# A change to a kernel

A Trainium2 kernel in raw Bass. Each change is traced through the code before it is run; then its result is given, and at the end why.

## The inputs

From the reference program:

~~~python
kernel_name = 'mk_macaron_d2_jaxref_r8_4b9b11'
~~~

The reference program's inputs, by name, type and shape:

~~~text
L0_attn_x: float32 [8, 512, 128]
L0_attn_ln1_g: float32 [128]
L0_attn_ln1_b: float32 [128]
L0_attn_ln2_g: float32 [128]
L0_attn_ln2_b: float32 [128]
L0_attn_Wq: float32 [128, 128]
L0_attn_bq: float32 [128]
L0_attn_Wk: float32 [128, 128]
L0_attn_bk: float32 [128]
L0_attn_Wv: float32 [128, 128]
L0_attn_bv: float32 [128]
L0_attn_Wi: float32 [128, 1]
L0_attn_bi: float32 [1]
L0_attn_Wf: float32 [128, 1]
L0_attn_bf: float32 [1]
L0_attn_Wo: float32 [128, 128]
L0_attn_bo: float32 [128]
L0_attn_W1: float32 [128, 384]
L0_attn_b1: float32 [384]
L0_attn_W2: float32 [384, 128]
L0_attn_b2: float32 [128]
L0_ffn_norm_w: float32 [128]
L0_ffn_w1: float32 [512, 128]
L0_ffn_w3: float32 [512, 128]
L0_ffn_w2: float32 [128, 512]
L0_ffn_gate_w: float32 [8, 128]
L0_ffn_a1: float32 [8, 16, 128]
L0_ffn_b1: float32 [8, 512, 16]
L0_ffn_a3: float32 [8, 16, 128]
L0_ffn_b3: float32 [8, 512, 16]
L0_ffn_a2: float32 [8, 16, 512]
L0_ffn_b2: float32 [8, 128, 16]
L1_attn_Wk: float32 [128, 128]
L1_attn_Wq: float32 [128, 128]
L1_attn_Wv: float32 [128, 128]
L1_attn_Wa: float32 [128, 128]
L1_attn_Wb: float32 [128, 128]
L1_ffn_centroids: float32 [8, 128]
L1_ffn_ln_g: float32 [8, 128]
L1_ffn_ln_b: float32 [8, 128]
L1_ffn_w1: float32 [8, 128, 512]
L1_ffn_b1: float32 [8, 512]
L1_ffn_w2: float32 [8, 512, 128]
L1_ffn_b2: float32 [8, 128]
~~~

## The kernel

This version passes the check below. Parts that the changes do not touch are left out, as marked.

~~~python
from contextlib import ExitStack
import numpy as np
import concourse.bass as bass
from concourse import mybir
F32 = mybir.dt.float32
F32R = mybir.dt.float32r
BF16 = mybir.dt.bfloat16
I32 = mybir.dt.int32
ALU = mybir.AluOpType
ACT = mybir.ActivationFunctionType
AX = mybir.AxisListType.X
P = 128
T = 4
# ... lines 14 to 19 left out
EPS_LN, EPS_RMS, EPS_DEN = 1e-5, 1e-6, 1e-6
# ... lines 21 to 27 left out
A_COL, MEAN_COL, ALPHA_COL, ID_COL, W = P, P + 1, P + 2, P + 3, P + 4
# ... lines 29 to 33 left out
    def __init__(self, sem, k=1):
        self.sem, self.k = sem, k
    def __call__(self, g, n=None):
        return self.sem, max(g * self.k + (self.k if n is None else n), 0)
def lane(n, count):
    return n if 0 <= n < count else None
class Slot:
    def __init__(self, m):
        self.m = m
        self.stat, self.pre, self.main, self.tail = (lane(m + n, MAINS) for n in (2, 1, 0, -1))
        self.a_stat, self.a_pre, self.a_gate, self.a_norm, self.a_up, self.a_down = (lane(m - n, NCH) for n in range(1, 7))
        self.r_stat, self.r_pre, self.r_sort = (lane(m - n, NCH) for n in (9, 10, 11))
SLOTS = [Slot(m) for m in range(-2, MAINS + 3)]
def build(nc, d, out):
    with ExitStack() as ctx:
        def sb(name, shape, dt=F32):
            return ctx.enter_context(nc.sbuf_tensor(name, shape, dt))
        def sem(name, per_item=1):
            return Sem(ctx.enter_context(nc.semaphore(name)), per_item)
        def tok(ap):
            return ap.rearrange("p (t d) -> p t d", t=T)
        def fl(ap):
            return ap.rearrange("p t d -> p (t d)")
        def rows(t):
            return slice(t * P, (t + 1) * P)
        bank = [ctx.enter_context(nc.psum_tensor(f"bank{i}", [P, S], F32)) for i in range(8)]
        x = sb("x", [P, NCH * T, P])
        ident = sb("ident", [P, P]); ident_bf = sb("ident_bf", [P, P], BF16)
        neghalf = sb("neghalf", [P, 2 * T])
        pri = sb("pri", [P, T, E])
        w2 = sb("w2", [P, J, P]); a2 = sb("a2", [P, J, P]); b2 = sb("b2", [P, P])
        gate = sb("gate", [P, E]); normw = sb("normw", [P, 1])
        vecs = sb("vecs", [P, 8]); bif = sb("bif", [P, 2]); half = sb("half", [P, 3]); wif = sb("wif", [P, 2])
        wi_b = sb("wi_b", [P, P]); wf_b = sb("wf_b", [P, P])
        wv = sb("wv", [P, P]); wo = sb("wo", [P, P])
        wm1 = sb("wm1", [P, JM * P]); bm1 = sb("bm1", [P, JM]); wm2 = sb("wm2", [P, JM, P])
        wk_l1 = sb("wk_l1", [P, P]); wq_l1 = sb("wq_l1", [P, P]); wv_l1 = sb("wv_l1", [P, P])
        waT = sb("waT", [P, P]); wbT = sb("wbT", [P, P])
        wak = sb("wak", [P, P]); gmat = sb("gmat", [P, P]); wuT = sb("wuT", [P, P])
# ... lines 73 to 78 stand in the diff
        oh = [sb(f"oh{i}", [P, T, E, R], BF16) for i in range(2)]
        mT = [[sb(f"mT{i}{k}", [P, S]) for k in range(2)] for i in range(2)]
        mdT = sb("mdT", [P, S])
        wT = [[sb(f"wT{i}{k}", [P, S]) for k in range(2)] for i in range(2)]
        ua, ud = [sb(f"ua{k}", [P, S]) for k in range(2)], [sb(f"ud{k}", [P, S]) for k in range(2)]
        sil = [sb(f"sil{i}", [P, S]) for i in range(2)]
        act_ = [[sb(f"act{s}{j}", [P, S]) for j in range(J)] for s in range(2)]
        gsum = [sb(f"gsum{i}", [P, S]) for i in range(2)]
        r1 = sb("r1", [P, S]); r2 = sb("r2", [P, S]); oT = sb("oT", [P, S])
        w1, w3, b1, b3 = act_[0]
        a1, a3 = act_[1][0][:, 0:P], act_[1][0][:, P:2 * P]
        stats_a = sb("stats_a", [P, T, 6]); part_a = sb("part_a", [P, 4, T])
        mv_a = [sb(f"mv_a{i}", [P, T]) for i in range(2)]; sc_a = [sb(f"sc_a{i}", [P, 4, T]) for i in range(2)]
        nb_a = [sb(f"nb_a{i}", [P, 2, T]) for i in range(2)]
        yn_a = sb("yn_a", [P, T, P]); ys = [sb(f"ys{i}", [P, T, P]) for i in range(2)]
        hT = sb("hT", [P, S])
        gi = sb("gi", [P, S]); gf = sb("gf", [P, S]); go = sb("go", [P, S])
        iv = sb("iv", [P, S]); num = sb("num", [P, S]); den = sb("den", [P, S]); oaT = sb("oaT", [P, S])
        denc = sb("denc", [P, 2, T])
        z, h2, h2T = sb("z", [P, T, P]), sb("h2", [P, T, P]), sb("h2T", [P, S])
        msq = [sb(f"msq{j}", [P, S]) for j in range(JM)]; moT = sb("moT", [P, S])
        stats_z = sb("stats_z", [P, T, 6]); part_z = sb("part_z", [P, 4, T])
        mv_z = sb("mv_z", [P, T]); sc_z = sb("sc_z", [P, 2, T]); nb_z = sb("nb_z", [P, T])
        lower = sb("lower", [P, P]); lower_bf = sb("lower_bf", [P, P], BF16); ones_bf = sb("ones_bf", [P, P], BF16); ones = sb("ones", [P, 1])
        token_i = sb("token_i", [P, NCH * T], I32); token = sb("token", [P, NCH * T])
        region = sb("region", [P, E]); one8 = sb("one8", [P, E]); tile_i = sb("tile_i", [P, MORE], I32)
        tile_no = sb("tile_no", [P, MORE]); place_i = sb("place_i", [P, QT], I32); place = sb("place", [P, QT])
        stats_r = sb("stats_r", [P, T, 6]); part_r = sb("part_r", [P, 4, T])
        mv_r = [sb(f"mv_r{i}", [P, T]) for i in range(2)]; sc_r = [sb(f"sc_r{i}", [P, 4, T]) for i in range(2)]
        nb_r = sb("nb_r", [P, T])
        yw4 = sb("yw", [P, 4, T, W]); yw = [yw4[:, i, :, :] for i in range(4)]
        zrow = yw4[:, :, :, :].rearrange("p i t w -> p (i t w)")
        yn4 = [w[:, :, 0:P] for w in yw]
        xnT = sb("xnT", [P, S])
        lg = sb("lg", [P, T, E]); gt = sb("gt", [P, T, E]); pr = sb("pr", [P, T, E]); mx1 = sb("mx1", [P, 2, T])
        oh1 = [sb(f"oh1{i}", [P, T + 1, E], BF16) for i in range(2)]
# ... lines 115 to 124 left out
        beyond = sb("beyond", [P, NT, QT])
        eb1r = sb("eb1r", [E * J, P]); eb1T = sb("eb1T", [P, E, J]); eb2r = sb("eb2r", [E, P]); eb2T = sb("eb2T", [P, E])
        rows_in = nc.dram_tensor("rows_in", [NROWS, W], F32, kind="Internal").ap()
        rows_out = nc.dram_tensor("rows_out", [NCH * S, P], F32, kind="Internal").ap()
        stats_l = sb("stats_l", [P, T, 6]); part_l = sb("part_l", [P, 4, T])
        mv_l = [sb(f"mv_l{i}", [P, T]) for i in range(2)]; sc_l = [sb(f"sc_l{i}", [P, 2, T]) for i in range(2)]
        yn_l = [yn_f, yn_a]
        yT, zT, pr_, pT = [tT, hT], mT[0], act_[0][0:2], act_[0][2:4]
        vu = [z, h2]
        nb_l = sb("nb_l", [P, T]); nmx = sb("nmx", [P, 2]); rs = sb("rs", [P, 2]); rsi = sb("rsi", [P, T])
        with nc.sbuf_tensor("split", [P, 29 * S], F32R) as split:
            def parts(n, width=S):
                return tuple(split[:, (n + k) * S:(n + k) * S + width] for k in range(2))
            w1s, w3s, b1s, b3s = parts(0), parts(2), parts(4), parts(6)
            a1s, a3s = (tuple(split[:, 8 * S + (k + i) * P:8 * S + (k + i + 1) * P] for k in range(2)) for i in (0, 2))
            ts = [parts(9), parts(11)]
            uas = [[parts(13 + 8 * p + 2 * i) for i in range(2)] for p in range(2)]
            uds = [[parts(17 + 8 * p + 2 * i) for i in range(2)] for p in range(2)]
        xin = [sb(f"xin{i}", [P, QT, W]) for i in range(4)]
        xlT = [sb(f"xlT{i}", [P, Q]) for i in range(2)]
        e1 = [sb(f"e1{i}", [P, J * P]) for i in range(3)]; e2 = [sb(f"e2{i}", [P, J, P]) for i in range(3)]
        hT_e = [sb(f"hT_e{i}", [P, J, Q]) for i in range(2)]
        ob = [sb(f"ob{i}", [P, QT, P]) for i in range(4)]; oT_e = [sb(f"oT_e{i}", [P, Q]) for i in range(2)]
        ids = [sb(f"ids{i}", [P, QT], I32) for i in range(4)]; share = [sb(f"share{i}", [P, QT]) for i in range(4)]
        whole = lambda *pairs: [(t[tuple([slice(None)] * len(d[n].shape))], d[n]) for n, t in pairs]
        first_loads = whole(("normw", normw), ("gate", gate))
        ffn_loads = [(a1, d["a1"]), (a3, d["a3"])] + whole(("b1", b1), ("w1", w1), ("b3", b3), ("w3", w3), ("a2", a2), ("w2", w2), ("b2", b2))
        loads = whole(
            ("wif", wif), ("wv", wv), ("wo", wo), ("wm1", wm1),
            ("bm1", bm1), ("wm2", wm2), ("wk_l1", wk_l1), ("wq_l1", wq_l1), ("wv_l1", wv_l1), ("waT", waT), ("wbT", wbT),
            ("cen", cen), ("lng", lng), ("lnb", lnb))
        loads += [(vecs[:, 0:7], d["vecs"]), (bif[:, :], d["bif"].to_broadcast([P, 2])),
                  (eb1r[:, :], d["eb1"].rearrange("o (n p) -> (o n) p", p=P)), (eb2r[:, :], d["eb2"].rearrange("o (n p) -> (o n) p", p=P))]
        first_loaded, ffn_loaded, weights_loaded = sem("first_loaded"), sem("ffn_loaded"), sem("weights_loaded")
        x0_loaded, x_loaded = sem("x0_loaded"), sem("x_loaded")
        zeroed, constants = sem("zeroed"), sem("constants", 4 + E)
# ... lines 161 to 167 stand in the diff
        u_ready, u_masked, u_high, u_low = sem("u_ready", 2), sem("u_masked", 4), sem("u_high", 4), sem("u_low", 4)
        h1_ready, h3_ready, silu_done, act_done, weighted = (
            sem(n, 8) for n in ("h1_ready", "h3_ready", "silu_done", "act_done", "weighted"))
        summed, w2_used, v_ready, r_done, r_ready = sem("summed", 4), sem("w2_used", 4), sem("v_ready", 2), sem("r_done", 2), sem("r_ready")
        out_ready, outT_saved, back_ready, xf_done = sem("out_ready"), sem("outT_saved"), sem("back_ready"), sem("xf_done")
        bn_a, stat_a, rstd_a, normed_a, ynT_a, hT_saved = (
            sem("bn_a", 4), sem("stat_a"), sem("rstd_a", 2), sem("normed_a", 2), sem("ynT_a"), sem("hT_saved"))
        gates_ready, gates_saved, gates_done, scan_steps, oa_ready = sem("gates_ready", 4), sem("gates_saved", 3), sem("gates_done", 3), sem("scan_steps", 3), sem("oa_ready")
        den_ready, den_steps, oab_ready, z_ready, z_added = sem("den_ready"), sem("den_steps", 2), sem("oab_ready"), sem("z_ready"), sem("z_added")
        bn_z, stat_z, rstd_z, normed_z, h2T_ready, h2T_saved = (
            sem("bn_z", 4), sem("stat_z"), sem("rstd_z", 2), sem("normed_z"), sem("h2T_ready"), sem("h2T_saved"))
        m_ready, m_saved, m_leaky, m_squared = sem("m_ready", 3), sem("m_saved", 3), sem("m_leaky", 3), sem("m_squared", 3)
        mo_ready, moT_saved, mback_ready, xa_done = sem("mo_ready"), sem("moT_saved"), sem("mback_ready"), sem("xa_done")
        bn_r, stat_r, rstd_r, inv_steps = sem("bn_r", 4), sem("stat_r"), sem("rstd_r", 2), sem("inv_steps", 2)
        numbered, normed_r, ynT_r, xnT_saved = sem("numbered"), sem("normed_r"), sem("ynT_r"), sem("xnT_saved")
        aff_ready, top1_steps, alpha_arg, alpha_tanh, alpha_ready = (
            sem("aff_ready"), sem("top1_steps", 6), sem("alpha_arg"), sem("alpha_tanh"), sem("alpha_ready"))
        rank_ready, rank_read, row_steps, rows_ready = (
            sem("rank_ready"), sem("rank_read"), sem("row_steps", 3), sem("rows_ready"))
        scattered = [sem(f"scattered{i}", 16 * T) for i in range(4)]
        routing_reset = sem("routing_reset")
        tab_steps, tabs_ready, beyond_steps, beyond_ready = (
            sem("tab_steps", 11), sem("tabs_ready"), sem("beyond_steps", 2), sem("beyond_ready", 2))
        tile_in = [sem(f"tile_in{i}", 16) for i in range(4)]
        wts_in = [sem(f"wts_in{i}", 32) for i in range(3)]
        tile_T, xlT_saved, hid_ready, relu_act, relu_dve, o_ready, ob_ready = (
            sem("tile_T"), sem("xlT_saved"), sem("hid_ready", 2), sem("relu_act", 2), sem("relu_dve", 2), sem("o_ready"), sem("ob_ready"))
        ids_ready, outT_e, oT_e_saved = sem("ids_ready"), sem("outT_e"), sem("oT_e_saved")
        tile_out = [sem(f"tile_out{i}", 16 * QT) for i in range(4)]
        based = sem("based")
        fetched = [sem(f"fetched{i}", 16) for i in range(NCH)]
        bn_l, stat_l, rstd_l, normed_l, ynT_l = (
            sem("bn_l", 4), sem("stat_l"), sem("rstd_l", 2), sem("normed_l"), sem("ynT_l"))
        yT_saved, zT_ready, zT_saved, v1_ready, v1_saved = (
            sem("yT_saved"), sem("zT_ready"), sem("zT_saved"), sem("v1_ready"), sem("v1_saved"))
        sc_ready, nmax_done, exp_done, pT_ready, pT_saved = (
# ... lines 204 to 228 left out
        def xc(c):
            return x[:, (c % NCH) * T:(c % NCH + 1) * T, :]
# ... lines 231 to 235 left out
        def _(sp):
# ... lines 237 to 249 left out
            for call in range(CALLS):
# ... lines 251 to 282 left out
                if call == 0:
                    for c in range(NCH):
                        sp.dma_start(xc(c), rows_out[c * S:(c + 1) * S, :].rearrange("(t p) d -> p t d", p=P)).then_inc(fetched[c].sem, 16)
        @block.tensor
        def _(pe):
# ... lines 288 to 308 left out
            def first_layer(s):
# ... lines 310 to 369 left out
                def pre_T():
                    if q is None:
                        return
                    pe.wait_ge(*normed_f(q))
                    pe.wait_ge(*u_masked(q - 1))
                    transpose4(BPRE, lambda t: yn_f[:, t, :]).then_inc(ynT_f.sem, 1)
# ... lines 376 to 731 left out
            keep_busy(34)
            pe.wait_ge(*scattered[3](NCH // 2 - 1))
            keep_busy(9)
            tiles(1, 4, expert)
        @block.scalar
        def _(act):
            af = nc.scalar.activation
            def products():
                act.wait_ge(prod_ready.sem, 2)
                af(wak[:, :], bank[0][:, 0:P], ACT.Copy).then_inc(prod_saved.sem, 1)
                af(wuT[:, :], bank[1][:, 0:P], ACT.Copy).then_inc(prod_saved.sem, 1)
                act.wait_ge(prod_ready.sem, 3)
                af(eb1T[:, :, :].rearrange("p e j -> p (e j)"), bank[3][:, 0:E * J], ACT.Copy)
                af(eb2T[:, :], bank[3][:, E * J:E * J + E], ACT.Copy).then_inc(prod_saved.sem, 1)
                act.wait_ge(prod_ready.sem, 4)
                af(gmat[:, :], bank[2][:, 0:P], ACT.Copy).then_inc(prod_saved.sem, 1)
            def first_layer(s):
                g, q, l = s.main, s.pre, s.tail
                def silu(k):
                    if g is None:
                        return
                    act.wait_ge(*h1_ready(g, k))
                    act.wait_ge(*act_done(g, k - 2))
                    af(sil[(k - 1) % 2][:, :], bank[BH1[STEPS[k - 1][0] % 2]][:, :], ACT.Silu).then_inc(silu_done.sem, 1)
                def pre_T():
                    if q is None:
                        return
                    act.wait_ge(*ynT_f(q))
                    act.wait_ge(*t_low(q - 1))
                    act.wait_ge(*h3_ready(q - 2))
                    if q == 0:
                        act.wait_ge(first_loaded.sem, 16 * len(first_loads))
                    af(tT[:, :], bank[BPRE][:, :], ACT.Copy, scale=normw[:, 0:1])
                    af(ts[q % 2][0], bank[BPRE][:, :], ACT.Copy, scale=normw[:, 0:1]).then_inc(t_ready.sem, 1)
                    if q == 0:
                        act.wait_ge(ffn_loaded.sem, 16 * len(ffn_loads))
# ... lines 768 to 773 stand in the diff
                    act.wait_ge(*delta(q))
                    act.wait_ge(*maskT_ready(q - 1))
                    af(th[:, :], dlt[:, :], ACT.Tanh, scale=0.5).then_inc(tanh_done.sem, 1)
                    act.wait_ge(*tanh_done(q))
                    af(wts[:, :], th[:, :], ACT.Copy, scale=-0.5, bias=0.5).then_inc(slot_w.sem, 1)
                def mask(n):
                    if q is None:
                        return
                    if n < 3:
                        act.wait_ge(*maskT_ready(q, n + 1))
                    else:
                        act.wait_ge(*maskT_saved(q, 3))
                    if n == 0:
                        act.wait_ge(*r_done(q - 2))
                    if n == 2:
                        act.wait_ge(*weighted(q - 2))
                    dst = (mT[q % 2] + wT[q % 2])[n]
                    if n < 3:
                        ins = af(dst[:, :], bank[BPRE][:, :], ACT.Copy)
                    else:
                        ins = af(dst[:, :], wT[q % 2][0][:, :], ACT.Copy, scale=-1.0, bias=1.0)
                    ins.then_inc(maskT_saved.sem, 1)
                def up_high(i):
                    if q is None:
                        return
                    act.wait_ge(*h3_ready(q - 2))
                    for k, (dst, src) in enumerate(((uas[q % 2][i][0], ua[i]), (uds[q % 2][i][0], ud[i]))):
                        act.wait_ge(*u_masked(q, 2 * i + k + 1))
                        af(dst, src[:, :], ACT.Copy).then_inc(u_high.sem, 1)
                def out_T():
                    if l is None:
                        return
                    act.wait_ge(*out_ready(l))
                    act.wait_ge(*back_ready(l - 1))
                    af(oT[:, :], bank[BOUT][:, :], ACT.Copy).then_inc(outT_saved.sem, 1)
                def a_mid_norm():
                    n = s.a_up
# ... lines 811 to 814 left out
                    for t in range(T):
                        last = af(h2[:, t, :], z[:, t, :], ACT.Identity, bias=nb_z[:, t:t + 1], scale=sc_z[:, 1, t:t + 1])
                    last.then_inc(normed_z.sem, 1)
                def a_out():
# ... lines 819 to 823 left out
                    af(moT[:, :], bank[BSIDE][:, :], ACT.Identity, bias=vecs[:, 6:7]).then_inc(moT_saved.sem, 1)
                def a_mid_T():
# ... lines 826 to 830 left out
                    af(h2T[:, :], bank[BV][:, :], ACT.Identity, bias=vecs[:, 3:4], scale=vecs[:, 2:3]).then_inc(h2T_saved.sem, 1)
                def a_mid(j):
# ... lines 833 to 837 left out
                    af(msq[j][:, :], bank[BV][:, :], ACT.Identity, bias=bm1[:, j:j + 1]).then_inc(m_saved.sem, 1)
# ... lines 839 to 844 left out
                def a_gate(i):
# ... lines 846 to 851 left out
                    af(dst[:, :], bank[BSIDE][:, :], ACT.Tanh, bias=half[:, i:i + 1], scale=0.5).then_inc(gates_saved.sem, 1)
                    act.wait_ge(*gates_saved(n, i + 1))
                    af(dst[:, :], dst[:, :], ACT.Copy, scale=0.5, bias=0.5).then_inc(gates_done.sem, 1)
                def a_norm(row):
# ... lines 856 to 863 left out
                    for t in range(T):
                        last = af((ys[n % 2], yn_a)[row][:, t, :], xc(n)[:, t, :], ACT.Identity, bias=nb_a[n % 2][:, row, t:t + 1],
                                  scale=sc_a[n % 2][:, 2 + row, t:t + 1])
                    last.then_inc(normed_a.sem, 1)
                def a_T():
# ... lines 869 to 871 left out
                    if n == 0:
                        act.wait_ge(weights_loaded.sem, 16 * len(loads))
                        for k, w in enumerate((wi_b, wf_b)):
                            af(w[:, :], wif[:, k:k + 1].to_broadcast([P, P]), ACT.Copy).then_inc(spread.sem, 1)
                        af(half[:, 0:2], bif[:, :], ACT.Copy, scale=0.5).then_inc(spread.sem, 1)
                        af(half[:, 2:3], vecs[:, 5:6], ACT.Copy, scale=0.5).then_inc(spread.sem, 1)
                        act.wait_ge(spread.sem, 4)
                    act.wait_ge(*ynT_a(n))
                    act.wait_ge(*gates_ready(n - 1))
                    af(hT[:, :], bank[BSIDE][:, :], ACT.Identity, bias=vecs[:, 1:2], scale=vecs[:, 0:1]).then_inc(hT_saved.sem, 1)
                silu(1)
                pre_T()
                a_T()
                silu(2)
                a_mid_norm()
                silu(3)
                a_norm(0)
                if s.m <= MAINS:
                    r_norm(s.r_pre)
                slot_weights()
                a_out()
                silu(4)
                out_T()
                silu(5)
                mask(0)
                a_mid_T()
                r_alpha(s.r_sort)
                r_T(s.r_pre, BSIDE)
                mask(1)
                silu(6)
                a_mid(0)
                mask(2)
                mask(3)
                a_gate(0)
                silu(7)
                a_mid(1)
                a_gate(1)
                a_mid(2)
                silu(8)
# ... lines 911 to 916 stand in the diff
                a_norm(1)
                if s.m >= MAINS:
                    r_norm(s.r_stat)
            def r_norm(n):
                if n is None:
                    return
                act.wait_ge(*rstd_r(n))
                if n == 0:
                    act.wait_ge(rows_zeroed.sem, 16 * (NROWS // P // ZROWS))
                act.wait_ge(*scattered[n % 4](n // 4 - 1))
                for t in range(T):
                    last = af(yn4[n % 4][:, t, :], xc(n)[:, t, :], ACT.Identity, bias=nb_r[:, t:t + 1], scale=sc_r[n % 2][:, 3, t:t + 1])
                last.then_inc(normed_r.sem, 1)
            def r_T(n, b):
                if n is None:
                    return
                act.wait_ge(*ynT_r(n))
                act.wait_ge(*aff_ready(n - 1))
                af(xnT[:, :], bank[b][:, :], ACT.Copy).then_inc(xnT_saved.sem, 1)
            def r_alpha(n):
                if n is None:
                    return
                act.wait_ge(*alpha_arg(n))
                act.wait_ge(*alpha_ready(n - 1))
                af(alt[:, :], ala[:, :], ACT.Tanh, scale=0.5).then_inc(alpha_tanh.sem, 1)
            kept = {}
            def expert(n0, n1, n2):
                if n0 is not None:
                    p, e = n0 % 2, experts(act, kept, n0)
                    act.wait_ge(*tile_T(n0))
                    act.wait_ge(*hid_ready(n0 - 2))
                    af(xlT[p][:, :], bank[6 + p][:, 0:Q], ACT.Identity, bias=lnb[:, e], scale=lng[:, e]).then_inc(xlT_saved.sem, 1)
                if n1 is not None:
                    p, e = n1 % 2, experts(act, kept, n1)
                    act.wait_ge(*hid_ready(n1, 1))
                    act.wait_ge(*outT_e(n1 - 2))
                    for j in range(2):
                        af(hT_e[p][:, j, :], bank[2 * p][:, j * Q:(j + 1) * Q], ACT.Relu, bias=eb1T[:, e, j]).then_inc(relu_act.sem, 1)
                if n2 is not None:
# ... lines 956 to 958 left out
                    for q in range(QT):
                        last = af(base[:, q, :], rows_[:, q, 0:P], ACT.Identity, bias=rows_[:, q, MEAN_COL:MEAN_COL + 1],
                                  scale=rows_[:, q, A_COL:A_COL + 1])
                    last.then_inc(based.sem, 1)
            def second_layer_slot(st, pre, main, r_st, srt):
                def weight(n):
# ... lines 965 to 970 left out
                    af(pr_[k][:, :], bank[k][:, :], ACT.Exp, bias=nmx[:, k:k + 1], accum_out=rs[:, k:k + 1]).then_inc(exp_done.sem, 1)
# ... lines 972 to 994 left out
                def y_norm():
# ... lines 996 to 999 left out
                    for t in range(T):
                        last = af(yn_l[st % 2][:, t, :], xc(st)[:, t, :], ACT.Identity, bias=nb_l[:, t:t + 1],
                                  scale=sc_l[st % 2][:, 1, t:t + 1])
# ... lines 1003 to 1028 left out
        def _(dve):
            v = nc.vector
            bc = lambda ap: ap.unsqueeze(2).to_broadcast([P, T, E])
            def aggregate(n, halves, tmp, mean, half, done, ready, squares):
                even, odd = (lambda i: halves[:, :, i]), (lambda i: halves[:, :, 3 + i])
                dve.wait_ge(*done(n, 1))
                v.tensor_tensor(tmp[:, 0, :], even(1), odd(1), ALU.add)
                v.tensor_tensor(tmp[:, 1, :], even(1), odd(1), ALU.subtract)
                v.tensor_tensor(tmp[:, 2, :], even(2), odd(2), ALU.add).then_inc(done.sem, 1)
                dve.wait_ge(*done(n, 2))
                v.tensor_scalar(mean[:, :], tmp[:, 0, :], half, None, ALU.mult)
                v.scalar_tensor_tensor(tmp[:, 3, :], tmp[:, 1, :], 0.25, tmp[:, 1, :], ALU.mult, ALU.mult).then_inc(done.sem, 1)
                dve.wait_ge(*done(n, 3))
                v.scalar_tensor_tensor(tmp[:, 0, :], tmp[:, 2, :], 1.0 / P, tmp[:, 3, :], ALU.mult, ALU.add).then_inc(done.sem, 1)
                dve.wait_ge(*done(n, 4))
                for dst, f, c in squares:
                    last = v.tensor_scalar(dst, tmp[:, 0, :], f, c, ALU.mult, ALU.add)
                last.then_inc(ready.sem, 1)
            def moments(src, stats, done):
                for t in range(T):
                    last = v.bn_stats(stats[:, t, :], src[:, t, :])
                last.then_inc(done.sem, 1)
            PLAIN = (1.0, EPS_LN)
            TWICE = (1.0 + EPS_LN, EPS_LN * EPS_LN)
            RMS = (1.0 + EPS_RMS, EPS_RMS * EPS_LN)
            def first_layer(s):
                g, q, l = s.main, s.pre, s.tail
                def act(k):
                    if g is None:
                        return
                    j, e = STEPS[k - 1]
                    a = act_[e][j]
                    dve.wait_ge(*silu_done(g, k))
                    dve.wait_ge(*h3_ready(g, k))
                    dve.wait_ge(*v_ready(g - 1, e + 1))
                    dve.wait_ge(*summed(g - 1, j + 1))
                    v.tensor_tensor(a[:, :], bank[BH3[j % 2]][:, :], sil[(k - 1) % 2][:, :], ALU.mult).then_inc(act_done.sem, 1)
                    dve.wait_ge(*act_done(g, k))
# ... lines 1067 to 1083 stand in the diff
                        return
                    if n == 0:
                        dve.wait_ge(x0_loaded.sem, 16)
                    elif n == 1:
                        dve.wait_ge(x_loaded.sem, 16)
                    elif n >= NCH:
# ... lines 1090 to 1096 stand in the diff
                    f = 5 * i
                    view = lambda c: bank[BPRE][:, c * T * E:(c + 1) * T * E].rearrange("p (t e) -> p t e", e=E)
                    l1, l2, gt2, pr2 = (view(c) for c in range(4))
                    lgt = (l1, l2)[i]
                    def link(ins, n):
                        ins.then_inc(top2_steps.sem, 1)
                        dve.wait_ge(*top2_steps(q, n))
                    if i == 0:
                        dve.wait_ge(*logits_ready(q))
                        dve.wait_ge(*maskT_ready(q - 1))
                    else:
                        dve.wait_ge(*onehots(q, 1))
                        link(v.scalar_tensor_tensor(l2, oh[0][:, :, :, 0], -3e38, l1, ALU.mult, ALU.add), 5)
                    link(v.tensor_reduce(mx[:, 2 * i, :], lgt, AX, ALU.max), f + 1)
                    link(v.tensor_tensor(gt2, lgt, bc(mx[:, 2 * i, :]), ALU.is_ge), f + 2)
                    link(v.tensor_tensor(pr2, gt2, pri[:, :, :], ALU.mult), f + 3)
                    link(v.tensor_reduce(mx[:, 2 * i + 1, :], pr2, AX, ALU.max), f + 4)
                    v.tensor_tensor(oh[i][:, :, :, :], pr2.unsqueeze(3).to_broadcast([P, T, E, R]),
                                    mx[:, 2 * i + 1, :].unsqueeze(2).unsqueeze(3).to_broadcast([P, T, E, R]), ALU.is_equal
                                    ).then_inc(onehots.sem, 1)
                    if i == 1:
                        dve.wait_ge(*tanh_done(q - 1))
                        v.tensor_tensor(dlt[:, :], mx[:, 2, :], mx[:, 0, :], ALU.subtract).then_inc(delta.sem, 1)
                def masked(i):
                    if q is None:
                        return
                    p = q % 2
                    dve.wait_ge(*u_ready(q, i + 1))
                    dve.wait_ge(*mdiff_ready(q))
                    dve.wait_ge(*u_low(q - 1))
                    v.tensor_tensor(ua[i][:, :], u_bank(q, i)[:, :], mT[p][0][:, :], ALU.mult).then_inc(u_masked.sem, 1)
                    v.tensor_tensor(ud[i][:, :], u_bank(q, i)[:, :], mdT[:, :], ALU.mult).then_inc(u_masked.sem, 1)
                def split_low(some):
                    if q != 0:
                        return
                    for n in some:
                        dst, w, f = SPLITS[n]
                        dve.wait_ge(weight_high.sem, n + 1)
                        v.scalar_tensor_tensor(dst[1], w, f, dst[0].bitcast(F32), ALU.mult, ALU.subtract).then_inc(weight_low.sem, 1)
# ... lines 1136 to 1147 left out
                def f_add():
# ... lines 1149 to 1151 left out
                    v.scalar_tensor_tensor(xc(l), tok(bank[BOUT][:, :]), 0.5, xc(l), ALU.mult, ALU.add).then_inc(xf_done.sem, 1)
                def a_stats():
# ... lines 1154 to 1157 left out
                    moments(xc(n), stats_a, bn_a)
                    dve.wait_ge(*normed_a(n - 2))
                    aggregate(n, stats_a, part_a, mv_a[n % 2], -0.5, bn_a, stat_a,
# ... lines 1161 to 1183 left out
                def a_mid_stats():
# ... lines 1185 to 1187 left out
                    aggregate(n, stats_z, part_z, mv_z, -0.5, bn_z, stat_z, [(sc_z[:, 0, :], *PLAIN)])
# ... lines 1189 to 1194 left out
                def a_add():
# ... lines 1196 to 1200 left out
                    v.tensor_tensor(xc(n), tok(bank[BSIDE][:, :]), xc(n), ALU.add).then_inc(xa_done.sem, 1)
                def a_scans():
                    n = s.a_gate
                    if n is None:
                        return
                    dve.wait_ge(*gates_done(n))
                    dve.wait_ge(*gates_ready(n))
                    dve.wait_ge(*den_ready(n - 1))
                    dve.wait_ge(*oa_ready(n - 1))
                    v.tensor_tensor_scan(den[:, :], gf[:, :], gi[:, :], 0.0, ALU.mult, ALU.add)
                    v.scalar_tensor_tensor(iv[:, :], bank[BSIDE][:, :], vecs[:, 4:5], gi[:, :], ALU.add, ALU.mult).then_inc(scan_steps.sem, 2)
                    dve.wait_ge(*scan_steps(n, 2))
                    v.tensor_tensor_scan(num[:, :], gf[:, :], iv[:, :], 0.0, ALU.mult, ALU.add).then_inc(scan_steps.sem, 1)
                r_factors(s.r_pre)
                act(1)
                split_low(LOW_DVE[:2])
                top2(0)
                act(2)
                a_den()
                top2(1)
                split_low(LOW_DVE[2:])
                second_values()
                a_mix()
                r_read(s.r_sort, BSIDE)
                a_mid_stats()
                act(3)
                r_top1(s.r_sort)
                act(4)
                a_add()
                f_stats()
                act(5)
                f_add()
                a_stats()
                act(6)
                r_stats(s.r_stat, xf_done, NCH)
                a_leaky(0)
                masked(0)
                act(7)
# ... lines 1239 to 1245 stand in the diff
                first_values()
            def r_stats(n, updated, first):
                if n is None:
                    return
                dve.wait_ge(*updated(n + first))
                moments(xc(n), stats_r, bn_r)
                dve.wait_ge(*normed_r(n - 1))
                dve.wait_ge(*numbered(n - 2))
                dve.wait_ge(*inv_steps(n - 2))
                aggregate(n, stats_r, part_r, mv_r[n % 2], -0.5, bn_r, stat_r, [(sc_r[n % 2][:, 0, :], *PLAIN), (sc_r[n % 2][:, 1, :], *TWICE)])
            def r_factors(n):
                if n is None:
                    return
                p, c, col = n % 2, n % NCH, lambda k: yw[n % 4][:, :, k:k + 1]
                dve.wait_ge(*rstd_r(n))
                v.tensor_tensor(invs[:, :], sc_r[p][:, 1, :], sc_r[p][:, 3, :], ALU.mult)
                v.tensor_scalar(rf[:, :], sc_r[p][:, 2, :], 0.5, 1.0, ALU.mult, ALU.add).then_inc(inv_steps.sem, 1)
                dve.wait_ge(*scattered[n % 4](n // 4 - 1))
                if n == 0:
                    dve.wait_ge(rows_zeroed.sem, 16 * (NROWS // P // ZROWS))
                v.tensor_scalar(col(MEAN_COL), mv_r[p][:, :].unsqueeze(2), -1.0, None, ALU.mult)
                v.tensor_copy(col(ID_COL), token[:, c * T:(c + 1) * T].unsqueeze(2))
                dve.wait_ge(*inv_steps(n, 1))
                v.tensor_tensor(col(A_COL), rf[:, :].unsqueeze(2), invs[:, :].unsqueeze(2), ALU.mult).then_inc(numbered.sem, 1)
                v.tensor_tensor(inv[p][:, :], invs[:, :], sc_r[p][:, 2, :], ALU.mult).then_inc(inv_steps.sem, 1)
            def r_read(n, b):
                if n is None:
                    return
                dve.wait_ge(*aff_ready(n))
                v.tensor_copy(lg[:, :, :].rearrange("p t e -> p (t e)"), bank[b][:, 0:T * E]).then_inc(top1_steps.sem, 1)
            def r_top1(n):
                if n is None:
                    return
                p = n % 2
                def link(ins, k):
                    ins.then_inc(top1_steps.sem, 1)
# ... lines 1282 to 1316 left out
            def tables(call):
# ... lines 1318 to 1327 left out
                link(v.tensor_tensor(cnt[:, :], nxt[:, :], region[:, :], ALU.subtract), 1)
# ... lines 1329 to 1331 left out
                v.tensor_tensor(climb[:, 0:E - 1], nxt[:, 1:E], nxt[:, 0:E - 1], ALU.subtract)
# ... lines 1333 to 1346 left out
                v.scalar_tensor_tensor(left[:, :], tab[:, 2, :], nxt[:, 0:1], row_f[:, :], ALU.add, ALU.subtract).then_inc(tab_steps.sem, 1)
# ... lines 1348 to 1379 left out
            def second_layer_slot(st, pre, main, r_st, srt):
# ... lines 1381 to 1392 left out
                def add(n):
# ... lines 1394 to 1397 left out
                    xi = xc(main)[:, n, :]
                    v.scalar_tensor_tensor(xi, bank[4 + n % 2][:, 0:P], rsi[:, n:n + 1], xi, ALU.mult, ALU.add).then_inc(ao_done.sem, 1)
                def y_stats():
# ... lines 1401 to 1403 left out
                    moments(xc(st), stats_l, bn_l)
                    dve.wait_ge(*normed_l(st - 2))
                    aggregate(st, stats_l, part_l, mv_l[st % 2], -0.5, bn_l, stat_l, [(sc_l[st % 2][:, 0, :], *PLAIN)])
# ... lines 1407 to 1437 left out
        def _(pool):
# ... lines 1439 to 1442 left out
                               pattern=[[-1, P]], channel_multiplier=1).then_inc(constants.sem, 1)
            pool.memset(neghalf[:, :], -0.5).then_inc(constants.sem, 1)
            pool.wait_ge(constants.sem, 1)
            pool.tensor_copy(ident_bf[:, :], ident[:, :]).then_inc(constants.sem, 1)
            for e in range(E):
                pool.memset(pri[:, :, e:e + 1], float(E - e)).then_inc(constants.sem, 1)
            pool.memset(ones[:, :], 1.0).then_inc(constants.sem, 1)
            pool.wait_ge(*constants(0))
            def first_layer(s):
                g, q, l = s.main, s.pre, s.tail
                def low():
                    if q is None:
                        return
                    pool.wait_ge(*t_ready(q))
                    pool.wait_ge(*h3_ready(q - 2))
                    pool.tensor_tensor(out=ts[q % 2][1], in0=tT[:, :], in1=ts[q % 2][0].bitcast(F32), op=ALU.subtract
                                       ).then_inc(t_low.sem, 1)
                    if q == 0:
                        for n in LOW_POOL:
                            dst, w, _ = SPLITS[n]
                            pool.wait_ge(weight_high.sem, n + 1)
                            pool.tensor_tensor(out=dst[1], in0=w, in1=dst[0].bitcast(F32), op=ALU.subtract).then_inc(weight_rest.sem, 1)
                def total(j):
                    if g is None:
                        return
                    pool.wait_ge(*weighted(g, STEP[j, 1]))
                    pool.wait_ge(*w2_used(g, j - 1))
                    pool.tensor_tensor(out=gsum[j % 2][:, :], in0=act_[0][j][:, :], in1=act_[1][j][:, :], op=ALU.add).then_inc(summed.sem, 1)
                def values():
                    if l is None:
                        return
                    pool.wait_ge(*r_done(l))
                    pool.tensor_tensor(out=r1[:, :], in0=r1[:, :], in1=r2[:, :], op=ALU.add).then_inc(r_ready.sem, 1)
                def f_scale():
                    n = s.stat
                    if n is None:
# ... lines 1479 to 1484 stand in the diff
                    pool.wait_ge(*maskT_saved(q, 2))
                    pool.wait_ge(*u_masked(q - 1))
                    pool.tensor_tensor(out=mdT[:, :], in0=mT[q % 2][1][:, :], in1=mT[q % 2][0][:, :], op=ALU.subtract
                                       ).then_inc(mdiff_ready.sem, 1)
                def up_low(i):
                    if q is None:
                        return
                    for k, (dst, src) in enumerate(((uas[q % 2][i], ua[i]), (uds[q % 2][i], ud[i]))):
                        pool.wait_ge(*u_high(q, 2 * i + k + 1))
                        pool.tensor_tensor(out=dst[1], in0=src[:, :], in1=dst[0].bitcast(F32), op=ALU.subtract).then_inc(u_low.sem, 1)
                def a_scale():
                    n = s.a_stat
                    if n is None:
                        return
                    pool.wait_ge(*stat_a(n))
                    sc = sc_a[n % 2]
                    pool.tensor_tensor(sc[:, 2:4, :], sc[:, 0:2, :], neghalf[:, :].rearrange("p (k t) -> p k t", t=T), ALU.pow
                                       ).then_inc(rstd_a.sem, 1)
                    pool.wait_ge(*rstd_a(n, 1))
                    pool.tensor_tensor(nb_a[n % 2][:, :, :], sc[:, 2:4, :], mv_a[n % 2][:, :].unsqueeze(1).to_broadcast([P, 2, T]), ALU.mult
                                       ).then_inc(rstd_a.sem, 1)
                def a_sum():
                    n = s.a_norm
                    if n is None:
                        return
                    pool.wait_ge(*z_ready(n))
                    pool.tensor_tensor(out=xc(n), in0=xc(n), in1=z[:, :, :], op=ALU.add).then_inc(z_added.sem, 1)
                def a_mid_scale():
                    n = s.a_norm
                    if n is None:
                        return
                    pool.wait_ge(*stat_z(n))
                    pool.tensor_tensor(sc_z[:, 1, :], sc_z[:, 0, :], neghalf[:, 0:T], ALU.pow).then_inc(rstd_z.sem, 1)
                    pool.wait_ge(*rstd_z(n, 1))
                    pool.tensor_tensor(nb_z[:, :], sc_z[:, 1, :], mv_z[:, :], ALU.mult).then_inc(rstd_z.sem, 1)
                def a_product():
# ... lines 1521 to 1644 left out
~~~

## The check

Each version is built for the chip and then run in the instruction-level simulator with its race detector on. The run must end, and the outputs must be finite and agree with the reference within bounds. A version can fail by a data race, a semaphore race, a deadlock, NaN or inf, wrong values, a read of memory that it has not written, or a refusal by the build. The simulator fills memory that was never written with NaN and refuses most reads of bytes that still belong to an earlier tile.

## Change 1, to the kernel above

~~~diff
--- before.py
+++ after.py
@@ -73,6 +73,7 @@
         cen = sb("cen", [P, E]); lng = sb("lng", [P, E]); lnb = sb("lnb", [P, E])
         stats_f = sb("stats_f", [P, T, 6]); part_f = sb("part_f", [P, 4, T])
         mv_f = [sb(f"mv_f{i}", [P, T]) for i in range(2)]; sc_f = [sb(f"sc_f{i}", [P, 2, T]) for i in range(2)]
+        nb_f = [sb(f"nb_f{i}", [P, T]) for i in range(2)]
         yn_f = sb("yn_f", [P, T, P])
         tT = sb("tT", [P, S])
         mx = sb("mx", [P, 4, T]); dlt = sb("dlt", [P, T]); th = sb("th", [P, T]); wts = sb("wts", [P, T])
@@ -161,7 +162,7 @@
         routing_constants, ranked, zrow_ready, rows_zeroed = sem("routing_constants", 8 + E), sem("ranked"), sem("zrow_ready"), sem("rows_zeroed")
         prod_ready, prod_saved, scaled, spread, weight_high, weight_low, weight_rest = (
             sem("prod_ready"), sem("prod_saved"), sem("scaled"), sem("spread"), sem("weight_high"), sem("weight_low"), sem("weight_rest"))
-        bn_f, stat_f, rstd_f, normed_f, ynT_f = sem("bn_f", 4), sem("stat_f"), sem("rstd_f"), sem("normed_f"), sem("ynT_f")
+        bn_f, stat_f, rstd_f, normed_f, ynT_f = sem("bn_f", 4), sem("stat_f"), sem("rstd_f", 2), sem("normed_f"), sem("ynT_f")
         t_ready, t_low, logits_ready, top2_steps = sem("t_ready"), sem("t_low"), sem("logits_ready"), sem("top2_steps", 9)
         onehots, delta, tanh_done, slot_w = sem("onehots", 2), sem("delta"), sem("tanh_done"), sem("slot_w")
         maskT_ready, maskT_saved, mdiff_ready = sem("maskT_ready", 3), sem("maskT_saved", 4), sem("mdiff_ready")
@@ -768,6 +769,15 @@
                         for dst, w, f in SPLITS:
                             af(dst[0], w, ACT.Copy, scale=f).then_inc(weight_high.sem, 1)
                         af(b2[:, :], b2[:, :], ACT.Copy, scale=LORA).then_inc(scaled.sem, 1)
+                def f_norm():
+                    n = s.stat
+                    if n is None:
+                        return
+                    act.wait_ge(*rstd_f(n))
+                    act.wait_ge(*ynT_f(n - 1))
+                    for t in range(T):
+                        last = af(yn_f[:, t, :], xc(n)[:, t, :], ACT.Identity, bias=nb_f[n % 2][:, t:t + 1], scale=sc_f[n % 2][:, 1, t:t + 1])
+                    last.then_inc(normed_f.sem, 1)
                 def slot_weights():
                     if q is None:
                         return
@@ -911,6 +921,7 @@
                 up_high(0)
                 a_gate(2)
                 up_high(1)
+                f_norm()
                 a_square(0)
                 a_square(1)
                 a_square(2)
@@ -1067,17 +1078,6 @@
                     if k == 1:
                         dve.wait_ge(*maskT_saved(g))
                     v.tensor_tensor(a[:, :], a[:, :], wT[g % 2][e][:, :], ALU.mult).then_inc(weighted.sem, 1)
-                def f_norm():
-                    n = s.stat
-                    if n is None:
-                        return
-                    p = n % 2
-                    dve.wait_ge(*rstd_f(n))
-                    dve.wait_ge(*ynT_f(n - 1))
-                    for t in range(T):
-                        last = v.tensor_scalar(yn_f[:, t, :], xc(n)[:, t, :], mv_f[p][:, t:t + 1], sc_f[p][:, 1, t:t + 1],
-                                               ALU.subtract, ALU.mult)
-                    last.then_inc(normed_f.sem, 1)
                 def f_stats():
                     n = s.stat
                     if n is None:
@@ -1090,7 +1090,7 @@
                         dve.wait_ge(*xa_done(n - NCH))
                     moments(xc(n), stats_f, bn_f)
                     dve.wait_ge(*normed_f(n - 2))
-                    aggregate(n, stats_f, part_f, mv_f[n % 2], 0.5, bn_f, stat_f, [(sc_f[n % 2][:, 0, :], *RMS)])
+                    aggregate(n, stats_f, part_f, mv_f[n % 2], -0.5, bn_f, stat_f, [(sc_f[n % 2][:, 0, :], *RMS)])
                 def top2(i):
                     if q is None:
                         return
@@ -1239,7 +1239,6 @@
                 masked(1)
                 act(8)
                 a_leaky(1)
-                f_norm()
                 r_rows(s.r_sort, BSIDE)
                 a_leaky(2)
                 a_scans()
@@ -1479,6 +1478,8 @@
                         return
                     pool.wait_ge(*stat_f(n))
                     pool.tensor_tensor(sc_f[n % 2][:, 1, :], sc_f[n % 2][:, 0, :], neghalf[:, 0:T], ALU.pow).then_inc(rstd_f.sem, 1)
+                    pool.wait_ge(*rstd_f(n, 1))
+                    pool.tensor_tensor(nb_f[n % 2][:, :], sc_f[n % 2][:, 1, :], mv_f[n % 2][:, :], ALU.mult).then_inc(rstd_f.sem, 1)
                 def mask_diff():
                     if q is None:
                         return
~~~

### Trace

**Step 1. Hunks in order.**
- Buffers: adds `nb_f[0..1]`, each `[P, T]` F32, 16 bytes per partition.
- Semaphores: `rstd_f` goes from one to two increments per item.
- Scalar queue: a new `f_norm` is defined. It reads `xc(n)`, `nb_f[n % 2]` and `sc_f[n % 2][:, 1]`, writes `yn_f` and increments `normed_f`.
- Scalar slot: `f_norm()` is called between `up_high(1)` and `a_square(0)`.
- Vector queue: the old `f_norm` definition is removed.
- Vector `f_stats`: `half` becomes -0.5, which touches `mv_f`.
- Vector slot: the call between `a_leaky(1)` and `r_rows` is removed.
- Pool `f_scale`: a wait and a multiply into `nb_f` are added.

**Step 2. Arithmetic.** `aggregate` writes `mean = tmp[:, 0] * half`. `tmp[:, 0]` is the sum of the even and odd means, so 0.5 gave +mean and -0.5 gives -mean. Does the sign reach the variance? `tmp[:, 3]` comes from `tmp[:, 1]` squared times 0.25, and `tmp[:, 0]` is rewritten from `tmp[:, 2]` and `tmp[:, 3]`. Neither reads `mean`, so `sc_f[:, 0]` is unchanged. Pool forms `nb_f = rstd * (-mean)`. The activation gives `rstd * x - rstd * mean`, equal to the old `(x - mean) * rstd` apart from rounding. The only printed readers of `mv_f` are the removed block and the new multiply. A reader in left-out lines would see the flipped sign, and nothing printed shows one.

**Step 3. Semaphore values of `rstd_f`.** With `k = 2`, `rstd_f(n, 1)` is 2n+1 and `rstd_f(n)` is 2n+2.
- n=0: the pow raises it to 1, Pool waits for 1, the multiply raises it to 2, and the scalar queue waits for 2.
- n=5: Pool waits for 11 and the scalar queue for 12.
- Last, n=MAINS-1: 2*MAINS-1 and 2*MAINS.

Can another increment meet the wait? Printed increments come only from Pool's two instructions, and the second is issued only after the first completed. The count is exact.

**Step 4. Operands.** Pool multiplies `[P, T]` F32 SBUF operands by plain `tensor_tensor`, with no PSUM. The activation takes SBUF input, a `[P, 1]` bias and a `[P, 1]` scale, which the Trainium skill's ScalarE page allows as per-partition pointers. Each trip covers `[P, P]` of `yn_f` for t = 0..3. Every column of `nb_f` is written before its read. The growth is 32 bytes of data, and a space total cannot be formed from the printed constants.

**Step 5. Visibility on Pool.** `nb_f` reads `sc_f[:, 1]`, which the preceding Pool instruction writes. The GPSIMD page says consecutive Pool instructions are no barrier between cores, and here `pool.wait_ge(*rstd_f(n, 1))` stands between them anyway. `mv_f[n % 2]` comes from the Vector queue. Its write is followed by waits `done(n, 3)` and `done(n, 4)` and then by the `stat_f` increment, for which Pool waits. Both reads see finished data.

**Step 6. Reuse of the two-slot buffers.** Item n rewrites `mv_f`, `sc_f` and `nb_f` of item n-2. The Vector queue waits `normed_f(n - 2)` before `aggregate`. For n=2 that value is 1, meaning scalar item 0 finished all four activations. That item had itself waited for `rstd_f(0)`, so Pool's read of `mv_f[0]` is over too. Pool's writes of item 2 follow `stat_f(2)`, which follows that wait. Does `sc_f[:, 1]` get overwritten under the scalar engine? The same chain forbids it.

**Step 7. What the removed Vector waits protected.** The old block made Vector wait for `rstd_f(n)`, hence for its own `stat_f(n)`. `part_f` and `stats_f` are single. In the next slot `pre` is n, and `top2(0)` waits `logits_ready(n)`. The logits need the transposed input, which rests on `ynT_f(n)`, then `normed_f(n)`, `rstd_f(n)` and `stat_f(n)`. `top2(0)` precedes `f_stats()`, so item n+1 writes `stats_f` and `part_f` only after item n's aggregation completed. The logits producer itself lies in left-out lines, but `bn_f(n, 2)` separately covers the reads of `stats_f`.

Next, Vector's lost wait on `ynT_f(n - 1)`. It guarded `yn_f`, which Vector no longer writes in printed code. `oh`, `ua`, `act_` and `bank[BPRE]` have their own waits: `maskT_ready(q - 1)`, `u_low(q - 1)`, `summed` and `v_ready`, and `logits_ready`.

**Step 8. Who orders `xc(n)` for the scalar engine?** Item 0 passes `x0_loaded` on Vector before `bn_stats`, and item 1 passes `x_loaded`. Items from NCH on pass `xa_done(n - NCH)`. The chain `stat_f(n)` to `rstd_f(n)` carries this to the scalar queue. The later writer is `f_add` of item n, three slots on, which produces `xf_done` from `bank[BOUT]` of that same item, whose output descends from `yn_f`. The new reads lie inside that window.

**Step 9. `yn_f` itself.** PE reads it after `normed_f(q)` and then increments `ynT_f`. The scalar block waits `ynT_f(n - 1)` before overwriting. At n=0 the value is 0, at n=1 it is 1, and at the last it is MAINS-1. In the second layer `yn_l[0]` is `yn_f`, written by the scalar `y_norm`, so those two writers now share one queue. `y_norm`'s own waits are left out and unchanged.

**Step 10. What PE learned from `normed_f`.** It used to imply Vector had passed `act(8)`, `masked(1)` and `a_leaky(1)`. `pre_T` on PE also waits `u_masked(q - 1)`, whose last increment is in `masked(1)` of that very slot, after `act(8)`. So only `a_leaky(1)` is lost, and its printed semaphore family has its own `m_leaky`. In exchange PE learns that the scalar `mask` copies out of `BPRE` are over. The bank's reuse is no weaker.

**Step 11. Deadlock.** Slot -2: stat=0 and pre is None, so the scalar queue waits for `rstd_f(0)`, fed by `f_stats` and `f_scale`, with no printed scalar input. Slot -1: stat=1, pre=0. Scalar `pre_T` needs `ynT_f(0)` from item 0, already normalized. `pre_T`, `slot_weights`, `mask` and `up_high` come before `f_norm(1)`, so Pool's `low`, `mask_diff` and `up_low(0..1)` are served even where they stand before `f_scale`. Vector's `f_stats` stands after `act(4)`, and `act(4)` needs `silu(4)`, which is earlier on the scalar queue.

Middle slot: behind `f_norm` wait `a_square`, `a_norm(1)` and perhaps `r_norm`. Vector's `f_stats` waits printed here need none of them from the same slot. Pool's order is left out. Formerly `f_scale` had to finish before Vector's `a_leaky(2)`, so it could not depend on `a_square(2)` or anything behind it on the scalar queue, if `a_square` follows `m_leaky` as named. That excludes `a_norm(1)` and `r_norm`. Slots with `stat` None return at once. No cycle appears.

**Step 12. Weighing.** No certain fault was met. The riskiest new access is the scalar read of `nb_f[n % 2]` and `sc_f[n % 2][:, 1]`, closed forward by `act.wait_ge(*rstd_f(n))` at 2n+2 and backward by `dve.wait_ge(*normed_f(n - 2))`. What remains is Pool's unseen order, an unseen reader of `mv_f`, and rounding near a tie in the routing. The forecast is that this version will pass.

Verdict before the run: it passes the check (chance of passing: 88 in 100).

### Result

The version passed the check. It also gave the right result on a Trainium2 chip.

## Why change 1 passed

A near version deadlocked:

~~~text
DeadlockException: Deadlock detected!
simulate(): machine quiescent with 7 timeline(s) still parked — deadlock:
  Core 0: PE is stuck at I-1250 (EventSemaphore, just before kernel.py:292): normed_f (Sem121) is 0 and must be >= 1. Nothing found on this core adds to it.
  Core 0: PL is stuck at I-14983 (EventSemaphore, just before kernel.py:1456): t_ready (Sem123) is 0 and must be >= 1. ACT I-6458 (Activation, kernel.py:766) would add 1, but comes 4 instructions after I-6455, where ACT is stuck; 15 more instructions would add to it.
[cut]
~~~

From that version to this one:

~~~diff
--- before.py
+++ after.py
@@ -922,4 +922,5 @@
                 a_gate(2)
                 up_high(1)
+                f_norm()
                 a_square(0)
                 a_square(1)
~~~

The change moves the only producer of `normed_f` from Vector to Scalar. The removed `last.then_inc(normed_f.sem, 1)` is replaced by one in the new Scalar helper, but a helper that is defined and never called issues nothing. The line that keeps the version right is the call `f_norm()` between `up_high(1)` and `a_square(0)`.

The near version differs by that call alone. Its message says PE waits for `normed_f` to be at least 1, finds 0, and "Nothing found on this core adds to it". That fits `pe.wait_ge(*normed_f(q))` at q = 0. PE therefore never reaches `.then_inc(ynT_f.sem, 1)`. ACT is stuck at I-6455, likely on `act.wait_ge(*ynT_f(q))`, four instructions before I-6458, which would raise `t_ready`; Pool waits for that in `low`.

With the call in place, slot -2 normalizes item 0 and slot -1 transposes it. The call's position also works: the Scalar copies that feed Pool and Vector earlier in the slot precede it. Data safety rests on `act.wait_ge(*rstd_f(n))` at 2n+2, `act.wait_ge(*ynT_f(n - 1))` and `dve.wait_ge(*normed_f(n - 2))`. The rule comes from code and message: each awaited increment must actually be issued.

The trace in hindsight. Steps 3, 6, 9 and 11 decided it: exact counts, guarded reuse and a call that Scalar reaches in slot -2.
Step 10 is false in "`masked(1)` of that very slot, after `act(8)`" and "only `a_leaky(1)` is lost". Vector issues `masked(1)`, then `act(8)`, then `a_leaky(1)`. So `u_masked(q - 1)` does not imply `act(8)`, and that implication is lost as well. PE's guard on the bank read by `act(8)` is left out.
Step 11 rests partly on left-out Pool order and on the assumed wait in `a_square`. Its argument excludes a dependence of `f_scale` on `a_square(2)` and later, not on the first two squares.
The pass settles, for the simulator, the unseen Pool order, a harmful `mv_f` reader and rounding. The chip run also gave the right result.

To carry over. When a block that is the sole producer of a semaphore moves to another engine, check that the new queue actually calls it, that the call precedes nothing its inputs need, and which orderings of the old queue the consumer loses.
